# A change to a kernel

A Trainium2 kernel in raw Bass. Each change is traced through the code before it is run; then its result is given, and at the end why.

## The reference

~~~python
import numpy as np
import jax
import jax.numpy as jnp
def _softmax(x, axis=-1):
    return jax.nn.softmax(x, axis=axis)
def _gelu(x):
    return jax.nn.gelu(x, approximate=True)
def _silu(x):
    return jax.nn.silu(x)
def _sigmoid(x):
    return jax.nn.sigmoid(x)
def _layernorm(x, axis=-1, eps=1e-05):
    m = jnp.mean(x, axis=axis, keepdims=True)
    v = jnp.var(x, axis=axis, keepdims=True)
    return (x - m) / jnp.sqrt(v + eps)
def _scatter_add(tgt, idx, src, axis=0):
    return tgt.at[idx].add(src)
def _segment_sum(src, seg, n):
    return jax.ops.segment_sum(src, seg, n)
kernel_name = 'mk_seq_postln_d1_jaxref_r8_e421c1'
def setup_inputs(seed: int=0):
    np.random.seed(seed)
    _w = jnp.asarray
    def _L0_attn_setup():
        import jax, jax.numpy as jnp
        import numpy as np
        NEG_INF = -1e+30
        def rotary_pos_emb(x):
            B, T, H, D = x.shape
            exponents = (jnp.arange(0, D, 2)[:D // 2] // D).astype(jnp.float32)
            freqs = 1.0 / jnp.power(jnp.float32(1000.0), exponents)
            theta = jnp.arange(T, dtype=jnp.float32)[:, None] * freqs[None, :]
            cos = jnp.cos(theta)[None, :, None, :]
            sin = jnp.sin(theta)[None, :, None, :]
            xr = x.astype(jnp.float32).reshape(B, T, H, D // 2, 2)
            x0, x1 = (xr[..., 0], xr[..., 1])
            out = jnp.stack([x0 * cos - x1 * sin, x0 * sin + x1 * cos], axis=-1)
            return out.reshape(B, T, H, D).astype(x.dtype)
        def attention_fwd(x, wq, wk, wv, wo, n_heads=32):
            B, T, C = x.shape
            hd = C // n_heads
            xq = (x @ wq.T).reshape(B, T, n_heads, hd)
            xk = (x @ wk.T).reshape(B, T, n_heads, hd)
            xv = (x @ wv.T).reshape(B, T, n_heads, hd)
            xq = rotary_pos_emb(xq)
            xk = rotary_pos_emb(xk)
            scale = hd ** (-0.5)
            scores = jnp.einsum('bqhd,bkhd->bhqk', xq, xk) * scale
            causal = jnp.tril(jnp.ones((T, T), dtype=bool))
            scores = jnp.where(causal[None, None], scores, NEG_INF)
            probs = jax.nn.softmax(scores.astype(jnp.float32), axis=-1).astype(xq.dtype)
            out = jnp.einsum('bhqk,bkhd->bqhd', probs, xv).reshape(B, T, C)
            return out @ wo.T
        key = jax.random.key(seed)
        ks = jax.random.split(key, 5)
        B, T, C = (2, 256, 512)
        s = 0.02
        return {'x': jax.random.normal(ks[0], (B, T, C), jnp.float32), 'wq': jax.random.normal(ks[1], (C, C), jnp.float32) * s, 'wk': jax.random.normal(ks[2], (C, C), jnp.float32) * s, 'wv': jax.random.normal(ks[3], (C, C), jnp.float32) * s, 'wo': jax.random.normal(ks[4], (C, C), jnp.float32) * s}
    _L0_attn_in = _L0_attn_setup()
    def _L0_ffn_setup():
        import jax, jax.numpy as jnp
        import numpy as np
        HIDDEN = 512
        INTER = 1376
        def _ternary_quantize(w):
            scale = jnp.mean(jnp.abs(w))
            return jnp.clip(jnp.round(w / scale), -1.0, 1.0) * scale
        key = jax.random.key(seed)
        kx, kg, ku, kd = jax.random.split(key, 4)
        x = jax.random.normal(kx, (2, 256, HIDDEN), dtype=jnp.float32)
        w_gate = _ternary_quantize(jax.random.normal(kg, (INTER, HIDDEN), dtype=jnp.float32) * 0.02)
        w_up = _ternary_quantize(jax.random.normal(ku, (INTER, HIDDEN), dtype=jnp.float32) * 0.02)
        w_down = _ternary_quantize(jax.random.normal(kd, (HIDDEN, INTER), dtype=jnp.float32) * 0.02)
        return {'x': x, 'w_gate': w_gate, 'w_up': w_up, 'w_down': w_down}
    _L0_ffn_in = _L0_ffn_setup()
    _d = {'L0_attn_x': _L0_attn_in['x'], 'L0_attn_wq': _L0_attn_in['wq'], 'L0_attn_wk': _L0_attn_in['wk'], 'L0_attn_wv': _L0_attn_in['wv'], 'L0_attn_wo': _L0_attn_in['wo'], 'L0_ffn_w_gate': _L0_ffn_in['w_gate'], 'L0_ffn_w_up': _L0_ffn_in['w_up'], 'L0_ffn_w_down': _L0_ffn_in['w_down']}
    _x0 = _d['L0_attn_x']
    _d['L0_attn_x'] = jax.random.normal(jax.random.fold_in(jax.random.key(seed), 1), (4, 256, 512), dtype=_x0.dtype)
    del _x0
    return _d
def reference(L0_attn_x, L0_attn_wq, L0_attn_wk, L0_attn_wv, L0_attn_wo, L0_ffn_w_gate, L0_ffn_w_up, L0_ffn_w_down):
    def _L0_attn_ref(x, wq, wk, wv, wo):
        import jax, jax.numpy as jnp
        import numpy as np
        NEG_INF = -1e+30
        def rotary_pos_emb(x):
            B, T, H, D = x.shape
            exponents = (jnp.arange(0, D, 2)[:D // 2] // D).astype(jnp.float32)
            freqs = 1.0 / jnp.power(jnp.float32(1000.0), exponents)
            theta = jnp.arange(T, dtype=jnp.float32)[:, None] * freqs[None, :]
            cos = jnp.cos(theta)[None, :, None, :]
            sin = jnp.sin(theta)[None, :, None, :]
            xr = x.astype(jnp.float32).reshape(B, T, H, D // 2, 2)
            x0, x1 = (xr[..., 0], xr[..., 1])
            out = jnp.stack([x0 * cos - x1 * sin, x0 * sin + x1 * cos], axis=-1)
            return out.reshape(B, T, H, D).astype(x.dtype)
        def attention_fwd(x, wq, wk, wv, wo, n_heads=32):
            B, T, C = x.shape
            hd = C // n_heads
            xq = (x @ wq.T).reshape(B, T, n_heads, hd)
            xk = (x @ wk.T).reshape(B, T, n_heads, hd)
            xv = (x @ wv.T).reshape(B, T, n_heads, hd)
            xq = rotary_pos_emb(xq)
            xk = rotary_pos_emb(xk)
            scale = hd ** (-0.5)
            scores = jnp.einsum('bqhd,bkhd->bhqk', xq, xk) * scale
            causal = jnp.tril(jnp.ones((T, T), dtype=bool))
            scores = jnp.where(causal[None, None], scores, NEG_INF)
            probs = jax.nn.softmax(scores.astype(jnp.float32), axis=-1).astype(xq.dtype)
            out = jnp.einsum('bhqk,bkhd->bqhd', probs, xv).reshape(B, T, C)
            return out @ wo.T
        return attention_fwd(x, wq, wk, wv, wo)
    def _L0_ffn_ref(x, w_gate, w_up, w_down):
        import jax, jax.numpy as jnp
        import numpy as np
        HIDDEN = 512
        INTER = 1376
        def _ternary_quantize(w):
            scale = jnp.mean(jnp.abs(w))
            return jnp.clip(jnp.round(w / scale), -1.0, 1.0) * scale
        xf = x.astype(jnp.float32) / 128.0
        gate = jnp.einsum('bsh,ih->bsi', xf, w_gate)
        up = jnp.einsum('bsh,ih->bsi', xf, w_up)
        inter = jax.nn.silu(gate) * up
        inter_q = jnp.trunc(jnp.clip(inter * 128.0, -128.0, 127.0)).astype(jnp.int8)
        down = jnp.einsum('bsi,hi->bsh', inter_q.astype(jnp.float32), w_down)
        out = jnp.trunc(jnp.clip(down * 128.0, -128.0, 127.0)).astype(jnp.int8)
        return out
    x = L0_attn_x
    x = _layernorm(x + _L0_attn_ref(x, L0_attn_wq, L0_attn_wk, L0_attn_wv, L0_attn_wo), axis=-1)
    x = _layernorm(x + _L0_ffn_ref(x, L0_ffn_w_gate, L0_ffn_w_up, L0_ffn_w_down), axis=-1)
    return x
_drawn_inputs = setup_inputs
def setup_inputs(seed=0):
    import zlib
    import numpy as np
    out = dict(_drawn_inputs(seed))
    spreads = {}
    factors = {'L0_attn_wq': 8.0, 'L0_attn_wk': 7.902}
    for name, (base, spread) in spreads.items():
        noise = np.random.default_rng([zlib.crc32(name.encode()), seed]).standard_normal(out[name].shape)
        drawn = base * np.exp(spread * noise) if base else spread * noise
        out[name] = jnp.asarray(drawn.astype(out[name].dtype))
    for name, factor in factors.items():
        out[name] = (out[name] * factor).astype(out[name].dtype)
    return out
~~~

## The kernel

This version passes the check below. Parts that the changes do not touch are left out, as marked.

~~~python
import concourse.bass as bass
from concourse import mybir
from contextlib import ExitStack
F32 = mybir.dt.float32
F32R = mybir.dt.float32r
BF16 = mybir.dt.bfloat16
ALU = mybir.AluOpType
ACT = mybir.ActivationFunctionType
P = 128
B, T, C, H, D = 4, 256, 512, 32, 16
INTER = 1376
NI = -(-INTER // P)
NT = T // P
NTT = B * NT
NC = C // P
SW = 3 * P
BIG = 1.0e30
HUGE = 3.0e38
SLOT = 8 * D
SROWS = 6 * D
QPAIR = 2
OCT = 8
PAIRS = H // QPAIR
OCTS = H // OCT
NP = B * PAIRS
NO = B * OCTS
NQ = NP // 2
MCOLS = 72
MROWS = SROWS + 2 * OCT
Q_AT = (slice(0, 3), slice(3, 6, 2), slice(4, 5))
K_AT = (slice(2, 5), slice(1, 6, 4), slice(0, 1))
PIECE1, PIECE2 = 2, 5
QUARTER = 0.25
TO_HALVES = 2.0 ** 23 - 512
TO_WHOLES = 1024 - QUARTER
FROM_WHOLES = -(2.0 ** 23 + 512)
EPS = 1e-5
HALF = 512
NHALF = B * T // HALF
K_ID = 0
K_MASK = K_ID + P
K_ROT = K_MASK + 2 * P
K_HALF = K_ROT + 4 * NT
NK = K_HALF + 1
LAG_ST, LAG_PV, LAG_M = 7, 10, 5
STEPS = NP + LAG_PV - 1
R_PTS = 10
DENSE = [("proj", m, 0, (0, 1, 4, 5, 0, 1)[m], -1, 0) for m in range(6)] + [("proj", t, 1, 6 + t, -1, 0) for t in range(NT)]
for b in range(B):
    g = b * PAIRS
    if b:
        DENSE += [("outp", 1, b - 2, 1, g - 1, 2)] if b > 1 else []
    if b == 0:
        DENSE += [("proj", m, 1, m % 2, at, n) for m, at, n in ((2, 1, 3), (3, 4, 3), (4, 7, 4), (5, 11, 4))]
# ... lines 55 to 66 left out
PIECE_STEPS = (2, 3, 6, 10)
HALF1_STEPS = ({0: [0, 1], 1: [2, 3]}, {1: [0], 2: [1], 3: [2], 4: [3]})
SECOND_Q = (2, 3)
GU_STEPS = (3 * PAIRS - 1, 3 * PAIRS + 1, 3 * PAIRS + 8, 3 * PAIRS + 12)
EARLY = 2
DOWN = [(t, 0, C) for t in range(NTT - 1)] + [(NTT - 1, 0, C // 2), (NTT - 1, C // 2, C)]
def chunks(item):
    return NC if item[0] in ("proj", "outp", "gate", "up") else 1
def ended(g):
    return [i for i in DENSE if i[5] and i[4] + i[5] - 1 == g]
def split_at(g):
    return [b * OCTS + c for b in range(B) for c in range(OCTS) if (b + 1) * PAIRS + PIECE_STEPS[c] == g]
UNITS = [(0, c, 1) for c in range(NC)] + [(w, c, 2) for w in (1, 2, 3) for c in range(0, NC, 2)]
def layer(nc, xT, x, wqkvo, wgu, wd, consts, out):
    ctx = ExitStack()
    with ctx:
        def sb(name, shape, dt, where=ctx):
            return where.enter_context(nc.sbuf_tensor(name, shape, dt))
        K = sb("K", [P, NK], F32)
        ident = K[:, K_ID:K_ID + P]
        Y03 = sb("Y03", [P, 4 * C], F32)
        XH, XR, XL = [None] * 2, [None] * 2, [None] * 2
# ... lines 89 to 96 left out
        def weights(w):
            return ((WQH[:, 0, :, :], WQL[:, 0, :, :]), (WQH[:, 1, :, :], WQL[:, 1, :, :]), (WVH, WVL), (WOH, WOL))[w]
        def y_tile(t):
            return (Y03, Y47)[t // 4][:, (t % 4) * C:(t % 4 + 1) * C]
        ph1 = ctx.enter_context(ExitStack())
        WQH = sb("WQH", [P, 2, NC, C], F32R, ph1)
        WQL = sb("WQL", [P, 2, NC, C], F32R, ph1)
        WVH = sb("WVH", [P, NC, C], F32R, ph1)
        WVL = sb("WVL", [P, NC, C], F32R, ph1)
# ... lines 106 to 110 left out
        RQ = sb("RQ", [P, 4, C], F32, ph1)
        QS = sb("QS", [P, 2, NT, H // 2 * P], BF16, ph1)
        QT = [sb(f"QT{o}", [P, 2, OCT, T], BF16, ph1) for o in range(OCTS)]
        with ExitStack() as ph0:
            w_raw = sb("w_raw", [P, 4, NC, C], F32, ph0)
        PTS = sb("PTS", [P, R_PTS, SW], F32, ph1)
        ON = sb("ON", [P, NC, T], F32, ph1)
        OH = sb("OH", [P, NC, T], F32R, ph1)
        OL = sb("OL", [P, NC, T], F32R, ph1)
        OTT = sb("OTT", [P, 2, T], F32, ph1)
        OPK = sb("OPK", [P, T], F32, ph1)
        SM = sb("SM", [P, 3, SW], BF16, ph1)
        MT = sb("MT", [P, 2, T], BF16, ph1)
        V = sb("V", [P, 2, NT, H, 2 * D], F32, ph1)
        WOH = sb("WOH", [P, NC, C], F32R, ph1)
        WOL = sb("WOL", [P, NC, C], F32R, ph1)
        RES = sb("RES", [P, NT, C], F32, ph1)
        MP = sb("MP", [P, 2, NT, MCOLS], BF16, ph1)
        nb = sb("nb", [P, 2, NT, OCT], F32, ph1)
        identb = sb("identb", [P, NT, P], BF16, ph1)
        maskb = sb("maskb", [P, NT, P], BF16, ph1)
        rden = sb("rden", [P, 2, T // 32], F32, ph1)
        mv = sb("mv", [P, NT, 8], F32, ph1)
        st = sb("st", [P, NT, 6], F32, ph1)
        ph1.close()
        with ExitStack() as ph3:
            d_a = sb("d_a", [P, 2, C], F32, ph3)
            d_s = sb("d_s", [P, 2, C], F32, ph3)
            d_n = sb("d_n", [P, 2, 2, C], F32, ph3)
            z = sb("z", [P, 2, C], F32, ph3)
            o = sb("o", [P, 2, C], F32, ph3)
        NS = 4
        GH = sb("GH", [P, NS, 2 * NC * P], F32R)
        GL = sb("GL", [P, NS, 2 * NC * P], F32R)
        YH = [sb("YH0", [P, NC, HALF], F32R)]
        YL = [sb("YL0", [P, NC, HALF], F32R)]
# ... lines 147 to 156 left out
        IQ = sb("IQ", [P, NI * B * T], F32R)
        DH = sb("DH", [P, NI, C], F32R)
        DL = sb("DL", [P, NI, C], F32R)
        bank = [ctx.enter_context(nc.psum_tensor(f"bank{i}", [P, 512], F32)) for i in range(4)]
        s_pair = ctx.enter_context(nc.psum_tensor("s_pair", [P, 2, 512], F32))
        st_pair = ctx.enter_context(nc.psum_tensor("st_pair", [P, 2, 512], F32))
        bank += [s_pair[:, 0, :], s_pair[:, 1, :], st_pair[:, 0, :], st_pair[:, 1, :]]
        bAV = bank[2]
        bS = (bank[4], bank[5], bank[3])
        bD, bG, bU = bank[2:4], bank[4:6], bank[6:8]
        bAhead = bank[3]
        def down_bank(j):
            return bank[2 + j % 3]
        names = """w_in0 w_in1 w_in2 w_in3 w_in4 w_in5 w_in6 w_in7 w_in8 w_in9 k_in x_in0 x_in1 x_in2 x_in3 xh0 xl0 xl1 xt_in0 xt_in1 xn_in gu_in0 gu_in1 wd_in0 wd_in1
                   ident mask pads v_init w_hi w_lo xh xl
                   proj vals t1 rope hi rest mid lo v_sb stk00 stk01 stk02 stk03 stk10 stk11 stk12 stk13 stk20 stk21 stk22 stk23 stk30 stk31 stk32 stk33 sc mx mp0 mp mt_t mt_c mq0 mq1 stt pr pv tt rd pk on oh ol yp
                   res ln_dve ln_var ln_rstd y_out yt yh yl
                   gu_hi gu_lo wd_hi wd_lo g_mm u_mm gu_out sil uv f_clip f_abs f_sgn f_whole iq
                   dn o_abs o_sgn o_half o_whole o_cut o_sum z_st z_mv z_var z_rstd z_out stored0 stored1""".split()
        S = {n: ctx.enter_context(nc.semaphore("s_" + n)) for n in names}
        block = ctx.enter_context(nc.Block())
        def wait(eng, name, value):
            if not (isinstance(value, int) and value <= 0):
                eng.wait_ge(S[name], value)
        def slots(n, m, half, at):
            a, t = divmod(m, NT)
            return QS[:, a, t, :].rearrange("p (h k d) -> p h k d", k=8, d=D)[:, :, at, :]
        def by_block(tile):
            return tile.rearrange("p a (k n) -> p a k n", n=2 * D)
        def normalise_packed(eng):
            r = rden[:, :, :].rearrange("p a (k o) -> p a k o", o=1).broadcast_to((P, 2, T // 32, D))
            return eng.tensor_tensor(OPK[:, :].rearrange("p (k a d) -> p a k d", a=2, d=D), by_block(OTT[:, :, :])[:, :, :, 0:D], r, ALU.mult)
        def max_slots(r):
            return MP[:, r, :, 0:2 * OCT].rearrange("p t (k h) -> p t k h", k=2)
        def rotated(m, half):
            heads = slice(half * (H // 2), (half + 1) * (H // 2))
            return RQ[:, m, :].rearrange("p (h o d) -> p h o d", o=1, d=D)[:, heads, :, :]
        @block.sync
        def _(sp):
            def load_xt(b):
                wait(sp, "proj", (b - 1) * 4)
                wait(sp, "vals", (b - 1) * NT)
                sp.dma_start(XR[b % 2][:, :, :], xT[b].rearrange("(c p) t -> p c t", p=P)).then_inc(S[f"xt_in{b % 2}"], 16)
            def load_xn(b):
                wait(sp, "y_out", b * NT)
                sp.dma_start(RES[:, :, :], x[b].rearrange("(t p) c -> p t c", p=P)).then_inc(S["xn_in"], 16)
            def stacks(k):
                b, o = divmod(k, OCTS)
                wait(sp, "stt", OCT * (k - OCTS) + OCT)
                for a in range(2):
                    for t in range(NT):
                        sp.wait_ge(S["lo"], b * 8 + (o // 2) * 4 + a * NT + t + 1)
                        sp.dma_start_transpose(QT[o][:, a, :, t * P:(t + 1) * P],
                                               QS[:, a, t, (o % 2) * OCT * P:(o % 2 + 1) * OCT * P]).then_inc(S[f"stk{o}{a * NT + t}"], 16)
            def load_gu(i, slot):
                sp.wait_ge(S["proj"], 4 * (B - 1))
                sp.wait_ge(S["vals"], NT * (B - 1))
                wait(sp, "gu_lo", i - 1)
                sp.dma_start(gu_raw[:, slot, :], wgu[bass.ds(i, 1)].rearrange("o p n -> p (o n)")).then_inc(S[f"gu_in{slot}"], 16)
            def load_wd(i, slot):
                wait(sp, "wd_lo", i - 1)
                sp.dma_start(wd_raw[:, slot, :], wd[bass.ds(i, 1)].rearrange("o p n -> p (o n)")).then_inc(S[f"wd_in{slot}"], 16)
# ... lines 219 to 265 left out
        def _(pool):
            nc.gpsimd.memset(T1[:, 0, :], 0.0).then_inc(S["v_init"], 1)
            for i in range(2):
                nc.gpsimd.memset(V[:, i, :, :, :], 0.0).then_inc(S["v_init"], 1)
                pool.wait_ge(S["v_init"], 2 * i + 2)
                nc.gpsimd.memset(V[:, i, :, :, D:D + 1], 1.0).then_inc(S["v_init"], 1)
            def split_gu(i, raw, slot):
                pool.wait_ge(S["gu_hi"], i + 1)
                nc.gpsimd.tensor_tensor(GL[:, slot, :], gu_raw[:, raw, :], GH[:, slot, :].bitcast(F32), ALU.subtract).then_inc(S["gu_lo"], 1)
            def split_wd(i, slot):
                pool.wait_ge(S["wd_hi"], i + 1)
                at = bass.ds(i, 1)
                nc.gpsimd.tensor_tensor(DL[:, at, :].rearrange("p o n -> p (o n)"), wd_raw[:, slot, :],
                                        DH[:, at, :].rearrange("p o n -> p (o n)").bitcast(F32), ALU.subtract).then_inc(S["wd_lo"], 1)
            def x_lo(n):
                pool.wait_ge(S["xh"], n)
                nc.gpsimd.tensor_tensor(XL[n % 2][:, :, :], XR[n % 2][:, :, :], XH[n % 2][:, :, :].bitcast(F32), ALU.subtract).then_inc(S["xl"], 1)
            def rest(n, half, m):
                pool.wait_ge(S["hi"], n * 8 + half * 4 + m + 1)
                nc.gpsimd.tensor_tensor(rotated(m, half), rotated(m, half), slots(n, m, half, slice(PIECE1, PIECE1 + 1)), ALU.subtract).then_inc(S["rest"], 1)
            def third_piece(n, half, m):
                pool.wait_ge(S["mid"], n * 8 + half * 4 + m + 1)
                at = (Q_AT, K_AT)[m // NT][2]
                nc.gpsimd.tensor_tensor(slots(n, m, half, at), rotated(m, half), slots(n, m, half, slice(PIECE2, PIECE2 + 1)), ALU.subtract).then_inc(S["lo"], 1)
            def rstd(n, t):
                pool.wait_ge(S["ln_var"], n * NT + t + 1)
                nc.gpsimd.tensor_tensor(mv[:, t, 3:4], mv[:, t, 2:3], K[:, K_HALF:K_HALF + 1], ALU.pow).then_inc(S["ln_rstd"], 1)
            def normalise(o):
                pool.wait_ge(S["rd"], o + 1)
                wait(pool, "on", o)
                normalise_packed(nc.gpsimd).then_inc(S["pk"], 1)
            def chan_lo(o):
                c = o % OCTS
                pool.wait_ge(S["oh"], o + 1)
                nc.gpsimd.tensor_tensor(OL[:, c, :], ON[:, c, :], OH[:, c, :].bitcast(F32), ALU.subtract).then_inc(S["ol"], 1)
            rest(0, 0, 0)
            rest(0, 0, 1)
            third_piece(0, 0, 0)
            third_piece(0, 0, 1)
            for m in (2, 3):
                rest(0, 0, m)
                third_piece(0, 0, m)
            for g in range(STEPS):
                b, s = divmod(g, PAIRS)
                if b < B:
                    for m in HALF1_STEPS[b > 0].get(s, []):
                        rest(b, 1, m)
                        if m:
                            third_piece(b, 1, m - 1)
                        if m == 3:
                            third_piece(b, 1, m)
                if b + 1 < B:
                    for m in {9: [0], 10: [1], 11: [2], 12: [3]}.get(s, []):
                        rest(b + 1, 0, m)
# ... lines 320 to 349 left out
            for t in range(NTT):
                pool.wait_ge(S["z_var"], t + 1)
                nc.gpsimd.tensor_tensor(mz[:, t % 2, 3:4], mz[:, t % 2, 2:3], K[:, K_HALF:K_HALF + 1], ALU.pow).then_inc(S["z_rstd"], 1)
        @block.scalar
        def _(act):
            def w_hi(u):
                w, c, n = UNITS[u]
                act.wait_ge(S[f"w_in{u}"], 16)
                nc.scalar.activation(weights(w)[0][:, c:c + n, :], w_raw[:, w, c:c + n, :], ACT.Copy).then_inc(S["w_hi"], 1)
            def x_hi_first(c):
                act.wait_ge(S[f"x_in{c}"], 16)
                nc.scalar.activation(XH[0][:, c, :], XR[0][:, c, :], ACT.Copy).then_inc(S["xh0"], 1)
            def x_hi(n):
                act.wait_ge(S[f"xt_in{n % 2}"], (n + 1) // 2 * 16)
                wait(act, "proj", (n - 1) * 4)
                wait(act, "vals", (n - 1) * NT)
                nc.scalar.activation(XH[n % 2][:, :, :], XR[n % 2][:, :, :], ACT.Copy).then_inc(S["xh"], 1)
            def sine(n, m, at):
                a, t = divmod(m, NT)
                act.wait_ge(S["proj"], n * 4 + m + 1)
                wait(act, "rope", n * 4 + m - 1)
                sin = K[:, K_ROT + 4 * t + 2 * a + 1:K_ROT + 4 * t + 2 * a + 2]
                nc.scalar.activation(T1[:, m % 2, :], bank[at][:, :], ACT.Copy, scale=sin).then_inc(S["t1"], 1)
            def values(n, t, at):
                act.wait_ge(S["vals"], n * NT + t + 1)
                wait(act, "pv", (n - 1) * (H // 4))
                act.wait_ge(S["v_init"], 5)
                nc.scalar.activation(V[:, n % 2, t, :, 0:D], bank[at][:, :].rearrange("p (h d) -> p h d", d=D), ACT.Copy).then_inc(S["v_sb"], 1)
            def first_piece(n, half, m):
                act.wait_ge(S["rope"], n * 4 + m + 1)
                for i in range(2):
                    wait(act, f"stk{i}{m}" if half else f"stk{2 + i}{m}", 16 * (n + half))
                at = (Q_AT, K_AT)[m // NT][0]
                nc.scalar.activation(slots(n, m, half, at), rotated(m, half).broadcast_to((P, H // 2, 3, D)), ACT.Copy).then_inc(S["hi"], 1)
            def second_piece(n, half, m):
                act.wait_ge(S["rest"], n * 8 + half * 4 + m + 1)
                at = (Q_AT, K_AT)[m // NT][1]
                nc.scalar.activation(slots(n, m, half, at), rotated(m, half).broadcast_to((P, H // 2, 2, D)), ACT.Copy).then_inc(S["mid"], 1)
            def max_out(g):
                act.wait_ge(S["mt_t"], g + 1)
                wait(act, f"mq{g % 2}", 16 * (g // 2))
                nc.scalar.activation(MT[0:2 * OCT, g % 2, :], bAV[0:2 * OCT, T:2 * T], ACT.Copy).then_inc(S["mt_c"], 1)
            def max_rows(g):
                act.wait_ge(S["mt_c"], g + 1)
                act.dma_start(QT[g % OCTS][SROWS:MROWS, 0, :, :],
                              MT[0:2 * OCT, g % 2, :].rearrange("p (o t) -> p o t", o=1).broadcast_to((2 * OCT, OCT, T))).then_inc(S[f"mq{g % 2}"], 16)
            def exps(p, half):
                wait(act, "pv", (2 * p - R_PTS) // 4 + 1)
                act.wait_ge(S["stt"], 2 * p + half + 1)
                nc.scalar.activation(PTS[:, (2 * p + half) % R_PTS, :], st_pair[:, half, 0:SW], ACT.Exp, scale=-1.0).then_inc(S["pr"], 1)
            def chan_hi(o):
                n, c = divmod(o, OCTS)
                act.wait_ge(S["on"], o + 1)
                wait(act, "yp", n * NT)
                nc.scalar.activation(OH[:, c, :], ON[:, c, :], ACT.Copy).then_inc(S["oh"], 1)
            def y_hi(t, at):
                half, r = divmod(t, NTT // NHALF)
                act.wait_ge(S["yt"], t + 1)
                act.wait_ge(S["vals"], NT * B)
                nc.scalar.activation(YH[half][:, :, r * P:(r + 1) * P], bank[at][:, :].rearrange("p (c t) -> p c t", c=NC), ACT.Copy).then_inc(S["yh"], 1)
            def evacuate(item):
                kind, n, b, at = item[:4]
# ... lines 412 to 417 left out
                elif kind == "gate":
                    act.wait_ge(S["g_mm"], n + 1)
                    act.wait_ge(S["lo"], 8 * B)
                    nc.scalar.activation(f_sil[:, n, :], bank[at][:, :], ACT.Copy).then_inc(S["gu_out"], 1)
                elif kind == "up":
                    act.wait_ge(S["u_mm"], n + 1)
                    for i in range(OCTS):
                        for m in range(2 * NT):
                            act.wait_ge(S[f"stk{i}{m}"], 16 * B)
                    nc.scalar.activation(f_v[:, n, :], bank[at][:, :], ACT.Copy).then_inc(S["gu_out"], 1)
            def split_gu(i, raw, slot, used):
                act.wait_ge(S[f"gu_in{raw}"], (i - raw) * 8 + 16)
                if isinstance(i, int) and i < NS:
                    act.wait_ge(S["proj"], 4 * B)
                wait(act, "u_mm", used)
                nc.scalar.activation(GH[:, slot, :], gu_raw[:, raw, :], ACT.Copy).then_inc(S["gu_hi"], 1)
            def split_wd(i, slot):
                act.wait_ge(S[f"wd_in{slot}"], (i - slot) * 8 + 16)
                nc.scalar.activation(DH[:, bass.ds(i, 1), :].rearrange("p o n -> p (o n)"), wd_raw[:, slot, :], ACT.Copy).then_inc(S["wd_hi"], 1)
            for c in range(NC):
                act.dma_start(w_raw[:, 0, c, :], wqkvo[0, c * P:(c + 1) * P]).then_inc(S[f"w_in{c}"], 16)
            for c in range(NC):
                x_hi_first(c)
                w_hi(c)
            w_hi(4)
            w_hi(5)
            act.wait_ge(S["k_in"], 16)
            for name, dst, at in (("ident", identb, K_ID), ("mask", maskb, K_MASK + P)):
                twice = K[:, at:at + P].rearrange("p (o k) -> p o k", o=1).broadcast_to((P, NT, P))
                nc.scalar.activation(dst[:, :, :], twice, ACT.Copy).then_inc(S[name], 1)
            sine(0, 0, DENSE[0][3])
            w_hi(6)
            first_piece(0, 0, 0)
            sine(0, 1, DENSE[1][3])
            w_hi(7)
            first_piece(0, 0, 1)
            sine(0, 2, DENSE[2][3])
            second_piece(0, 0, 0)
            second_piece(0, 0, 1)
# ... lines 457 to 515 left out
            def magnitude_and_sign(n):
                act.wait_ge(S["f_clip"], n + 1)
                nc.scalar.activation(f_a[:, :], f_c[:, :], ACT.Abs).then_inc(S["f_abs"], 1)
                nc.scalar.activation(f_s[:, :], f_c[:, :], ACT.Sign).then_inc(S["f_sgn"], 1)
# ... lines 520 to 561 left out
        def _(dve):
            def w_lo(u):
                w, c, n = UNITS[u]
                dve.wait_ge(S["w_hi"], u + 1)
                c = slice(c, c + n)
                hi, lo = (m[:, c, :] for m in weights(w))
                nc.vector.tensor_tensor(lo, w_raw[:, w, c, :], hi.bitcast(F32), ALU.subtract).then_inc(S["w_lo"], 1)
# ... lines 569 to 580 left out
            def maximum(p):
                g, u = divmod(2 * p, OCT)
                if u == 0:
                    wait(dve, "mp", g - 1)
                for half in range(2):
                    dve.wait_ge(S["sc"], 2 * p + half + 1)
                    for t, cols in ((0, slice(0, P)), (1, slice(P, SW))):
                        above = K[:, K_MASK + P:K_MASK + 2 * P] if t == 0 else K[:, K_MASK:K_MASK + 2 * P]
                        last = nc.vector.tensor_tensor_reduce(out=SM[:, (2 * p + half) % 3, cols], in0=bS[(2 * p + half) % 3][:, cols], in1=above, scale=1.0, scalar=HUGE,
                                                              op0=ALU.add, op1=ALU.min, accum_out=nb[:, g % 2, t, u + half:u + half + 1])
                    last.then_inc(S["mx"], 1)
            def max_pieces(g):
                dve.wait_ge(S["mx"], OCT * g + OCT)
                dve.wait_ge(S["pads"], 3)
                wait(dve, "mt_t", g - 1)
                r, slot = g % 2, max_slots(g % 2)
                nc.vector.tensor_scalar(slot[:, :, 0, :], nb[:, r, :, :], -1.0, None, ALU.mult).then_inc(S["mp0"], 1)
                dve.wait_ge(S["mp0"], g + 1)
                nc.vector.scalar_tensor_tensor(out=slot[:, :, 1, :], in0=nb[:, r, :, :], scalar=-1.0, in1=slot[:, :, 0, :],
                                               op0=ALU.mult, op1=ALU.subtract).then_inc(S["mp"], 1)
            def quad_to_tokens(q):
                o, odd = divmod(q, 2)
                dve.wait_ge(S["pv"], q + 1)
                wait(dve, "pk", o)
                nc.vector.transpose(OTT[:, odd, :], bAV[:, 0:T]).then_inc(S["tt"], 1)
                if odd:
                    dve.wait_ge(S["tt"], q + 1)
                    nc.vector.reciprocal(rden[:, :, :], by_block(OTT[:, :, :])[:, :, :, D]).then_inc(S["rd"], 1)
            def normalise_last():
                dve.wait_ge(S["rd"], NO)
                wait(dve, "on", NO - 1)
                normalise_packed(nc.vector).then_inc(S["pk"], 1)
            def octet_to_channels(o):
                dve.wait_ge(S["pk"], o + 1)
                wait(dve, "ol", o - OCTS + 1)
                nc.vector.transpose(ON[:, o % OCTS, :], OPK[:, :]).then_inc(S["on"], 1)
            def chan_lo_last():
                o, c = NO - 1, OCTS - 1
                dve.wait_ge(S["oh"], o + 1)
                dve.wait_ge(S["ol"], o)
                nc.vector.tensor_tensor(OL[:, c, :], ON[:, c, :], OH[:, c, :].bitcast(F32), ALU.subtract).then_inc(S["ol"], 1)
            def residual(n, t, at):
                dve.wait_ge(S["xn_in"], n * 16 + 16)
                dve.wait_ge(S["yp"], n * NT + t + 1)
                nc.vector.tensor_tensor(RES[:, t, :], bank[at][:, :], RES[:, t, :], ALU.add).then_inc(S["res"], 1)
                dve.wait_ge(S["res"], n * NT + t + 1)
                nc.vector.bn_stats(st[:, t, :], RES[:, t, :]).then_inc(S["ln_dve"], 1)
                dve.wait_ge(S["ln_dve"], n * 2 * NT + 2 * t + 1)
                nc.vector.bn_aggr(mv[:, t, 0:2], st[:, t, :]).then_inc(S["ln_dve"], 1)
                dve.wait_ge(S["ln_dve"], n * 2 * NT + 2 * t + 2)
                nc.vector.tensor_scalar(mv[:, t, 2:3], mv[:, t, 1:2], EPS, None, ALU.add).then_inc(S["ln_var"], 1)
            def layernorm(n, t):
                dve.wait_ge(S["ln_rstd"], n * NT + t + 1)
                nc.vector.tensor_scalar(y_tile(n * NT + t), RES[:, t, :], mv[:, t, 0:1], mv[:, t, 3:4],
                                        ALU.subtract, ALU.mult).then_inc(S["y_out"], 1)
            def y_lo(t, at):
                half, r = divmod(t, NTT // NHALF)
                dve.wait_ge(S["yh"], t + 1)
                nc.vector.tensor_tensor(YL[half][:, :, r * P:(r + 1) * P], bank[at][:, :].rearrange("p (c t) -> p c t", c=NC),
                                        YH[half][:, :, r * P:(r + 1) * P].bitcast(F32), ALU.subtract).then_inc(S["yl"], 1)
            def use(item):
                kind, n, b, at = item[:4]
                if kind == "proj" and n < 4:
                    rotate(b, n, at)
                elif kind == "outp":
                    residual(b, n, at)
                elif kind == "yt":
                    y_lo(n, at)
            strips = QS[:, :, :, :].rearrange("p a t (h k) -> p (a t) h k", k=P)
            nc.vector.memset(strips[:, :, :, SROWS:P], 0.0).then_inc(S["pads"], 1)
            dve.wait_ge(S["pads"], 1)
            own = QS[:, 1, :, :].rearrange("p t (o h k) -> p t o h k", h=OCT, k=P)
            for h in range(OCT):
                last = nc.vector.memset(own[:, :, :, h, SROWS + h:SROWS + h + OCT + 1:OCT], 1.0)
            last.then_inc(S["pads"], 1)
            nc.vector.memset(MP[:, :, :, :], 0.0).then_inc(S["pads"], 1)
            for c in range(NC):
                dve.wait_ge(S["xh0"], c + 1)
                nc.vector.tensor_tensor(XL[0][:, c, :], XR[0][:, c, :], XH[0][:, c, :].bitcast(F32), ALU.subtract).then_inc(S["xl0"], 1)
                w_lo(c)
            w_lo(4)
            w_lo(5)
            dve.wait_ge(S["k_in"], 16)
            rotate(0, 0, DENSE[0][3])
# ... lines 665 to 668 left out
            rotate(0, 3, DENSE[3][3])
            dve.wait_ge(S["xh"], 1)
            nc.vector.tensor_tensor(XL[1][:, :, :], XR[1][:, :, :], XH[1][:, :, :].bitcast(F32), ALU.subtract).then_inc(S["xl1"], 1)
            w_lo(8)
            w_lo(9)
            dve.wait_ge(S["w_lo"], len(UNITS))
            for g in range(STEPS):
                b, s = divmod(g, PAIRS)
# ... lines 677 to 690 left out
            def silu_up(n, slot, v):
                early = isinstance(n, int) and n < EARLY
                dve.wait_ge(S["sil"], n + 1)
                dve.wait_ge(S["gu_out" if early else "u_mm"], 2 * n + 2 if early else n + 1)
                nc.vector.tensor_tensor(f_v[:, v, :], f_sil[:, slot, :], f_v[:, v, :] if early else bU[slot][:, :], ALU.mult).then_inc(S["uv"], 1)
            def whole(src, halves, wholes, sem, count):
                nc.vector.tensor_scalar(halves, src, -QUARTER, TO_HALVES, ALU.add, ALU.add).then_inc(S[sem], 1)
                dve.wait_ge(S[sem], count + 1)
                nc.vector.tensor_scalar(wholes, halves, TO_WHOLES, FROM_WHOLES, ALU.add, ALU.add).then_inc(S[sem], 1)
                dve.wait_ge(S[sem], count + 2)
            def truncate(n, at, v):
                dve.wait_ge(S["uv"], n + 1)
                nc.vector.tensor_scalar(f_c[:, :], f_v[:, v, :], -128.0, 127.0, ALU.max, ALU.min).then_inc(S["f_clip"], 1)
                dve.wait_ge(S["f_abs"], n + 1)
                whole(f_a[:, :], f_n[:, 0, :], f_n[:, 1, :], "f_whole", n * 2)
                dve.wait_ge(S["f_sgn"], n + 1)
                nc.vector.tensor_tensor(IQ[:, bass.ds(at, HALF)], f_n[:, 1, :], f_s[:, :], ALU.mult).then_inc(S["iq"], 1)
# ... lines 708 to 736 left out
            def second_layernorm(t, parts):
                r = t % 2
                dve.wait_ge(S["z_rstd"], t + 1)
                if t >= 2:
                    dve.wait_ge(S[f"stored{r}"], 16 * (t // 2))
                for first, end in parts:
                    nc.vector.tensor_scalar(o[:, r, first:end], z[:, r, first:end], mz[:, r, 0:1], mz[:, r, 3:4], ALU.subtract, ALU.mult).then_inc(S["z_out"], 1)
# ... lines 744 to 767 left out
        def _(pe):
            def product(dst, c, ah, al, bh, bl):
                nc.tensor.matmul(dst, ah, bh, start=(c == 0), stop=False)
                nc.tensor.matmul(dst, ah, bl, start=False, stop=False)
                return nc.tensor.matmul(dst, al, bh, start=False, stop=(c == NC - 1))
            def wait_read(item):
                name, n, b = item[:3]
                sem, count = {"proj": ("rope", 4 * b + n + 1) if n < 4 else ("v_sb", NT * b + n - 3), "outp": ("res", NT * b + n + 1),
                              "yt": ("yl", n + 1), "gate": ("gu_out", 2 * n + 1), "up": ("gu_out", 2 * n + 2)}[name]
                pe.wait_ge(S[sem], count)
            def bank_free(item):
                before = [i for i in DENSE[:DENSE.index(item)] if i[3] == item[3]]
                if before:
                    wait_read(before[-1])
            def weights_by_y(dst, slot, k, c, half):
                wh, wl = (m[:, slot, :].rearrange("p (k c n) -> p k c n", k=2, c=NC) for m in (GH, GL))
                return product(dst[:, :], c, wh[:, k, c, :], wl[:, k, c, :], YH[half][:, c, :], YL[half][:, c, :])
            def strips(dst, slot, k, which):
                for c in which:
                    last = weights_by_y(dst, slot, k, c, 0)
                return last
            def ahead(cols):
                wh, wl = (m[:, 0, :].rearrange("p (k c n) -> p k c n", k=2, c=NC) for m in (GH, GL))
                for c in range(NC):
                    last = product(bAhead[:, cols], c, wh[:, 0, c, :], wl[:, 0, c, :], YH[1][:, c, cols], YL[1][:, c, cols])
                return last
            def dense(item, c):
                what, n, m, at = item[:4]
                dst = bank[at]
                if c == 0:
                    bank_free(item)
                if what == "proj":
                    w, t = divmod(n, NT)
                    if m == 0:
                        pe.wait_ge(S["xl0"], c + 1)
                    elif c == 0 and m == 1:
                        pe.wait_ge(S["xl1"], 1)
                    elif c == 0:
                        pe.wait_ge(S["xl"], m - 1)
                    pe.wait_ge(S["w_lo"], c + 1 if w == 0 else NC + 2 * (w - 1) + c // 2 + 1)
                    tok = slice(t * P, (t + 1) * P)
                    last = product(dst[:, :], c, XH[m % 2][:, c, tok], XL[m % 2][:, c, tok], weights(w)[0][:, c, :], weights(w)[1][:, c, :])
                    done = "proj" if w < 2 else "vals"
                elif what == "outp":
                    if c == 0:
                        pe.wait_ge(S["w_lo"], NC + 6)
                    pe.wait_ge(S["ol"], m * OCTS + c + 1)
                    tok = slice(n * P, (n + 1) * P)
                    last = product(dst[:, :], c, OH[:, c, tok], OL[:, c, tok], WOH[:, c, :], WOL[:, c, :])
                    done = "yp"
                elif what in ("gate", "up"):
                    if c == 0:
                        pe.wait_ge(S["gu_lo"], n + 1)
                        pe.wait_ge(S["yl"], NTT // 2)
                    last = weights_by_y(dst, n, what == "up", c, 0)
                    done = "g_mm" if what == "gate" else "u_mm"
                else:
                    pe.wait_ge(S["y_out"], n + 1)
                    for i in range(NC):
                        last = nc.tensor.transpose(dst[:, i * P:(i + 1) * P], y_tile(n)[:, i * P:(i + 1) * P], ident)
                    done = "yt"
                if c == chunks(item) - 1:
                    last.then_inc(S[done], 1)
            def maxima(g):
                pe.wait_ge(S["mp"], g + 1)
                wait(pe, "tt", 2 * g - 2)
                for t in range(NT):
                    last = nc.tensor.matmul(bAV[0:MCOLS, T + t * P:T + (t + 1) * P], MP[:, g % 2, t, :], identb[:, 0, :], start=True, stop=True)
                last.then_inc(S["mt_t"], 1)
            def scores(p):
                b, j = divmod(p, PAIRS)
                o = j // 4
                if j % 4 == 0:
                    for m in range(2 * NT):
                        pe.wait_ge(S[f"stk{o}{m}"], 16 * (b + 1))
                for half in range(2):
                    wait(pe, "mx", 2 * p + half - 2)
                    q = QT[o][0:SROWS, 0, (2 * j + half) % OCT, :]
                    k = QT[o][0:SROWS, 1, (2 * j + half) % OCT, :]
                    to = bS[(2 * p + half) % 3]
                    nc.tensor.matmul(to[:, 0:P], q[:, 0:P], k[:, 0:P], start=True, stop=True)
                    nc.tensor.matmul(to[:, P:SW], q[:, P:T], k[:, 0:T], start=True, stop=True).then_inc(S["sc"], 1)
            def shifted(p):
                b, j = divmod(p, PAIRS)
                g = p // 4
                if p == 0:
                    pe.wait_ge(S["rope"], 4 + NT)
                if p % 4 == 0:
                    pe.wait_ge(S[f"mq{g % 2}"], 16 * (g // 2 + 1))
                for half in range(2):
                    wait(pe, "pr", 2 * p + half - 1)
                    q = QT[g % OCTS][0:MROWS, 0, (2 * j + half) % OCT, :]
                    k = QT[g % OCTS][0:MROWS, 1, (2 * j + half) % OCT, :]
                    to = st_pair[:, half, :]
                    nc.tensor.matmul(to[:, 0:T], maskb[:, 0, :], identb[:, :, :], start=True, stop=False)
                    nc.tensor.matmul(to[:, P:T], k[:, P:T], q[:, P:T], start=False, stop=False)
                    nc.tensor.matmul(to[:, 0:P], k[:, 0:P], q[:, 0:P], start=False, stop=True)
                    nc.tensor.matmul(to[:, T:SW], k[:, 0:P], q[:, P:T], start=True, stop=True).then_inc(S["stt"], 1)
            def pv(q):
                b, g = divmod(q, H // 4)
                wait(pe, "tt", q)
                wait(pe, "mt_c", min((2 * q + LAG_PV - LAG_M) // 4 + 1, NO))
                pe.wait_ge(S["pr"], 4 * q + 4)
                if g == 0:
                    pe.wait_ge(S["v_sb"], b * NT + NT)
                for key, to, blocks in ((0, slice(0, T), slice(0, 3, 2)), (1, slice(P, T), slice(1, 2))):
                    for r in range(4):
                        probs = PTS[:, (4 * q + r) % R_PTS, :].rearrange("p (k q) -> p k q", q=P)[:, blocks, :]
                        last = nc.tensor.matmul(bAV[32 * r:32 * r + 32, to], V[:, b % 2, key, 4 * g + r, :], probs,
                                                start=(key == 0), stop=(key == 1))
                last.then_inc(S["pv"], 1)
            def gate(n, i, slot, half, bank):
                pe.wait_ge(S["gu_lo"], i + 1)
                if not (isinstance(n, int) and n < 4):
                    pe.wait_ge(S["sil"], n - 1)
                for c in range(NC):
                    last = weights_by_y(bG[bank], slot, 0, c, half)
                last.then_inc(S["g_mm"], 1)
            def up(n, slot, half, bank):
                if not (isinstance(n, int) and n < 4):
                    pe.wait_ge(S["uv"], n - 1)
                for c in range(NC):
                    last = weights_by_y(bU[bank], slot, 1, c, half)
                last.then_inc(S["u_mm"], 1)
            pe.wait_ge(S["v_init"], 1)
            for n in (C, C // 2, C // 2, C // 4):
                nc.tensor.matmul(st_pair[:, 0, 0:n], T1[:, 0, 0:P], T1[:, 0, 0:n], start=True, stop=True)
            for w in range(2):
                for c in range(NC):
                    for item in DENSE[w * NT:(w + 1) * NT]:
                        dense(item, c)
            for item in DENSE[2 * NT:4 * NT]:
                for c in range(NC):
                    dense(item, c)
            pe.wait_ge(S["ident"], 1)
            pe.wait_ge(S["mask"], 1)
            for at in (2, 3):
                wait_read(DENSE[at])
            last_outp = DENSE[-4:-2]
            for g in range(STEPS):
                if g < NP:
                    scores(g)
                if LAG_M <= g <= NP + 1 and (g - LAG_M) % 4 == 0:
                    maxima((g - LAG_M) // 4)
                if LAG_ST <= g < NP + LAG_ST:
# ... lines 913 to 920 left out
                if g in (NP + 1, NP + 2):
                    pe.wait_ge(S["mx"], 2 * NP)
                    pe.wait_ge(S["gu_lo"], 3)
                    last = strips(bG[0], 2, 0, (0, 1) if g == NP + 1 else (2, 3))
                    if g == NP + 2:
                        last.then_inc(S["g_mm"], 1)
                if g == NP + 4:
                    pe.wait_ge(S["gu_lo"], 4)
# ... lines 929 to 932 left out
            for item in last_outp:
                dense(item, 2)
            strips(bG[1], 3, 0, (1, 2, 3)).then_inc(S["g_mm"], 1)
            for item in last_outp:
                dense(item, 3)
            pe.wait_ge(S["pr"], 2 * NP)
            strips(bU[0], 2, 1, range(NC)).then_inc(S["u_mm"], 1)
            strips(bU[1], 3, 1, (0, 1, 2))
            dense(DENSE[-2], 0)
            strips(bU[1], 3, 1, (3,)).then_inc(S["u_mm"], 1)
            dense(DENSE[-1], 0)
            pe.wait_ge(S["yl"], NTT - 2)
            ahead(slice(0, HALF // 2))
            pe.wait_ge(S["yl"], NTT)
            for n in range(NS, 2 * NS):
                if n == NS:
                    ahead(slice(HALF // 2, HALF)).then_inc(S["g_mm"], 1)
                else:
                    gate(n, n - NS, n - NS, 1, n % 2)
# ... lines 952 to 976 left out
def kernel(**inputs):
# ... lines 978 to 980 left out
    def pairs_apart(w):
        return w.reshape(H, D // 2, 2, C).transpose(0, 2, 1, 3).reshape(C, C)
    def padded(w):
        return np.concatenate([w, np.zeros((NI * P - INTER, C), w.dtype)])
# ... lines 985 to 1002 left out
    for name, v in (("xT", xs.transpose(0, 2, 1)), ("x", xs), ("wqkvo", wqkvo), ("wgu", gu), ("wd", wd), ("consts", k)):
        v = np.ascontiguousarray(v)
        arrays[name] = v
        args.append(nc.dram_tensor(name, v.shape, mybir.dt.from_np(v.dtype), kind="ExternalInput").ap())
    args.append(nc.dram_tensor("out", (B * T, C), F32, kind="ExternalOutput").ap())
# ... lines 1008 to 1011 left out
~~~

## The check

Each version is built for the chip and then run in the instruction-level simulator with its race detector on. The run must end, and the outputs must be finite and agree with the reference within bounds. A version can fail by a data race, a semaphore race, a deadlock, NaN or inf, wrong values, a read of memory that it has not written, or a refusal by the build. The simulator fills memory that was never written with NaN and refuses most reads of bytes that still belong to an earlier tile.

## Change 1, to the kernel above

~~~diff
--- before.py
+++ after.py
@@ -42,7 +42,7 @@
 K_ROT = K_MASK + 2 * P
 K_HALF = K_ROT + 4 * NT
 NK = K_HALF + 1
-LAG_ST, LAG_PV, LAG_M = 7, 10, 5
+LAG_ST, LAG_CUT, LAG_PV, LAG_M = 7, 8, 10, 5
 STEPS = NP + LAG_PV - 1
 R_PTS = 10
 DENSE = [("proj", m, 0, (0, 1, 4, 5, 0, 1)[m], -1, 0) for m in range(6)] + [("proj", t, 1, 6 + t, -1, 0) for t in range(NT)]
@@ -127,8 +127,7 @@
         RES = sb("RES", [P, NT, C], F32, ph1)
         MP = sb("MP", [P, 2, NT, MCOLS], BF16, ph1)
         nb = sb("nb", [P, 2, NT, OCT], F32, ph1)
-        identb = sb("identb", [P, NT, P], BF16, ph1)
-        maskb = sb("maskb", [P, NT, P], BF16, ph1)
+        identb = sb("identb", [P, P], BF16, ph1)
         rden = sb("rden", [P, 2, T // 32], F32, ph1)
         mv = sb("mv", [P, NT, 8], F32, ph1)
         st = sb("st", [P, NT, 6], F32, ph1)
@@ -168,8 +167,8 @@
         def down_bank(j):
             return bank[2 + j % 3]
         names = """w_in0 w_in1 w_in2 w_in3 w_in4 w_in5 w_in6 w_in7 w_in8 w_in9 k_in x_in0 x_in1 x_in2 x_in3 xh0 xl0 xl1 xt_in0 xt_in1 xn_in gu_in0 gu_in1 wd_in0 wd_in1
-                   ident mask pads v_init w_hi w_lo xh xl
-                   proj vals t1 rope hi rest mid lo v_sb stk00 stk01 stk02 stk03 stk10 stk11 stk12 stk13 stk20 stk21 stk22 stk23 stk30 stk31 stk32 stk33 sc mx mp0 mp mt_t mt_c mq0 mq1 stt pr pv tt rd pk on oh ol yp
+                   ident pads v_init w_hi w_lo xh xl
+                   proj vals t1 rope hi rest mid lo v_sb stk00 stk01 stk02 stk03 stk10 stk11 stk12 stk13 stk20 stk21 stk22 stk23 stk30 stk31 stk32 stk33 sc mx mp0 mp mt_t mt_c mq0 mq1 stt pr cut pv tt rd pk on oh ol yp
                    res ln_dve ln_var ln_rstd y_out yt yh yl
                    gu_hi gu_lo wd_hi wd_lo g_mm u_mm gu_out sil uv f_clip f_abs f_sgn f_whole iq
                    dn o_abs o_sgn o_half o_whole o_cut o_sum z_st z_mv z_var z_rstd z_out stored0 stored1""".split()
@@ -290,6 +289,10 @@
             def rstd(n, t):
                 pool.wait_ge(S["ln_var"], n * NT + t + 1)
                 nc.gpsimd.tensor_tensor(mv[:, t, 3:4], mv[:, t, 2:3], K[:, K_HALF:K_HALF + 1], ALU.pow).then_inc(S["ln_rstd"], 1)
+            def cut(h):
+                pool.wait_ge(S["pr"], h + 1)
+                own = PTS[:, h % R_PTS, :].rearrange("p (k q) -> p k q", q=P)[:, 0:3:2, :]
+                nc.gpsimd.affine_select(own, own, [[0, 2], [1, P]], ALU.is_ge, zero, base=0, channel_multiplier=-1).then_inc(S["cut"], 1)
             def normalise(o):
                 pool.wait_ge(S["rd"], o + 1)
                 wait(pool, "on", o)
@@ -298,6 +301,7 @@
                 c = o % OCTS
                 pool.wait_ge(S["oh"], o + 1)
                 nc.gpsimd.tensor_tensor(OL[:, c, :], ON[:, c, :], OH[:, c, :].bitcast(F32), ALU.subtract).then_inc(S["ol"], 1)
+            zero = nc.gpsimd.to_reg(0.0)
             rest(0, 0, 0)
             rest(0, 0, 1)
             third_piece(0, 0, 0)
@@ -307,6 +311,9 @@
                 third_piece(0, 0, m)
             for g in range(STEPS):
                 b, s = divmod(g, PAIRS)
+                if LAG_CUT <= g < NP + LAG_CUT:
+                    for half in range(2):
+                        cut(2 * (g - LAG_CUT) + half)
                 if b < B:
                     for m in HALF1_STEPS[b > 0].get(s, []):
                         rest(b, 1, m)
@@ -442,9 +449,7 @@
             w_hi(4)
             w_hi(5)
             act.wait_ge(S["k_in"], 16)
-            for name, dst, at in (("ident", identb, K_ID), ("mask", maskb, K_MASK + P)):
-                twice = K[:, at:at + P].rearrange("p (o k) -> p o k", o=1).broadcast_to((P, NT, P))
-                nc.scalar.activation(dst[:, :, :], twice, ACT.Copy).then_inc(S[name], 1)
+            nc.scalar.activation(identb[:, :], ident, ACT.Copy).then_inc(S["ident"], 1)
             sine(0, 0, DENSE[0][3])
             w_hi(6)
             first_piece(0, 0, 0)
@@ -832,7 +837,7 @@
                 pe.wait_ge(S["mp"], g + 1)
                 wait(pe, "tt", 2 * g - 2)
                 for t in range(NT):
-                    last = nc.tensor.matmul(bAV[0:MCOLS, T + t * P:T + (t + 1) * P], MP[:, g % 2, t, :], identb[:, 0, :], start=True, stop=True)
+                    last = nc.tensor.matmul(bAV[0:MCOLS, T + t * P:T + (t + 1) * P], MP[:, g % 2, t, :], identb[:, :], start=True, stop=True)
                 last.then_inc(S["mt_t"], 1)
             def scores(p):
                 b, j = divmod(p, PAIRS)
@@ -859,20 +864,18 @@
                     q = QT[g % OCTS][0:MROWS, 0, (2 * j + half) % OCT, :]
                     k = QT[g % OCTS][0:MROWS, 1, (2 * j + half) % OCT, :]
                     to = st_pair[:, half, :]
-                    nc.tensor.matmul(to[:, 0:T], maskb[:, 0, :], identb[:, :, :], start=True, stop=False)
-                    nc.tensor.matmul(to[:, P:T], k[:, P:T], q[:, P:T], start=False, stop=False)
-                    nc.tensor.matmul(to[:, 0:P], k[:, 0:P], q[:, 0:P], start=False, stop=True)
-                    nc.tensor.matmul(to[:, T:SW], k[:, 0:P], q[:, P:T], start=True, stop=True).then_inc(S["stt"], 1)
+                    nc.tensor.matmul(to[:, 0:T], k[:, 0:P], q[:, 0:T], start=True, stop=True)
+                    nc.tensor.matmul(to[:, T:SW], k[:, P:T], q[:, P:T], start=True, stop=True).then_inc(S["stt"], 1)
             def pv(q):
                 b, g = divmod(q, H // 4)
                 wait(pe, "tt", q)
                 wait(pe, "mt_c", min((2 * q + LAG_PV - LAG_M) // 4 + 1, NO))
-                pe.wait_ge(S["pr"], 4 * q + 4)
+                pe.wait_ge(S["cut"], 4 * q + 4)
                 if g == 0:
                     pe.wait_ge(S["v_sb"], b * NT + NT)
-                for key, to, blocks in ((0, slice(0, T), slice(0, 3, 2)), (1, slice(P, T), slice(1, 2))):
+                for key, to, at in ((0, slice(0, T), slice(0, T)), (1, slice(P, T), slice(T, SW))):
                     for r in range(4):
-                        probs = PTS[:, (4 * q + r) % R_PTS, :].rearrange("p (k q) -> p k q", q=P)[:, blocks, :]
+                        probs = PTS[:, (4 * q + r) % R_PTS, at]
                         last = nc.tensor.matmul(bAV[32 * r:32 * r + 32, to], V[:, b % 2, key, 4 * g + r, :], probs,
                                                 start=(key == 0), stop=(key == 1))
                 last.then_inc(S["pv"], 1)
@@ -900,7 +903,6 @@
                 for c in range(NC):
                     dense(item, c)
             pe.wait_ge(S["ident"], 1)
-            pe.wait_ge(S["mask"], 1)
             for at in (2, 3):
                 wait_read(DENSE[at])
             last_outp = DENSE[-4:-2]
~~~

### Trace

1. The diff in order.
- `LAG_CUT` = 8 is added.
- `identb` becomes [P, P] BF16 and `maskb` goes. At 512 bytes per partition each, 768 bytes go, and `rden`, `mv`, `st` move down.
- Semaphore `mask` goes and `cut` comes.
- Pool gains `cut(h)`, the register `zero`, and two cuts per step from g = 8.
- ACT makes one `identb` copy instead of two doubled ones.
- `maxima` takes `identb[:, :]`.
- `shifted` drops the mask matmul and writes columns 0:T from key block 0 and T:SW from key block 1.
- `pv` waits on `cut` and reads contiguous columns of `PTS`.
- PE loses its wait on `mask`.

2. Layout. The old st columns were (k0,q0), (k1,q1), (k0,q1). The new ones are 0:P = (k0,q0), P:T = (k0,q1), T:SW = (k1,q1). `exps` copies 0:SW in the same order. `pv` key 0 reads `PTS` 0:256 into bAV 0:T; key 1 reads 256:384 into P:T. Both have matching widths and queries. The diagonal blocks are now 0 and 2, which is what `[:, 0:3:2, :]` picks. This is consistent.

3. PSUM flags in `shifted`. Is a partial sum lost by the second `start=True`? The Trainium skill's PSUM page says such a matmul clears bits over the bank, not data. The first matmul is a finished group, and nothing adds to 0:T afterwards. The result is 256 + 128 = 384 columns in one bank, all written. In `pv`, key 0 starts 0:T and key 1 adds to P:T with `start=False`, as before.

4. The predicate. Partitions of `PTS` are keys and the free index is the query. Pattern `[[0, 2], [1, P]]` with `channel_multiplier=-1` and base 0 gives q − p, and `is_ge` keeps key ≤ query. Block (k1,q1) uses the same local offsets, so it is right too. Block (k0,q1) is fully allowed and untouched. The operand is SBUF, so the ban on Pool touching PSUM is not met. The pattern has two free dims, as the view does. The Trainium skill does not say how the fill register is taken; `zero` is made before the first cut.

5. Values. Is an uncut entry harmful before the cut? `nb` comes from the scores in `bS` through the DVE mask in K, which is unchanged, so the maximum is over allowed keys only. A masked key then gives exp(score − max), which may be above 1. Score spread: q std is about 0.16·22.6 = 3.6, k the same, and 16 products times 0.25 give about 13. Early queries, above all query 0 with one allowed key, can see differences of 50 to 70. Overflow of fp32 needs about 88.7, reachable only in a rare tail over 128 head-and-batch pairs, perhaps one chance in six. Even then `affine_select` is a selection, not a product, so an inf would be replaced by 0 before `pv`. A residual risk remains if infinities on the way are reported.

6. Ordering of `PTS`. `cut(h)` waits `pr` ≥ h+1, so exp h is done. `pv(q)` waits `cut` ≥ 4q+4: heads 4q..4q+3 are cut, and through that wait `pr` is covered for the uncut block. Slot reuse: `exps(5)` writes slot 0 after `pv` ≥ 0//4+1 = 1, and `pv(0)` followed cut 4. For p = 7, slots 4 and 5 held heads 4 and 5 of `pv(1)`; (14−10)//4+1 = 2. A middle trip, p = 33: 56//4+1 = 15, and heads 56, 57 belong to `pv(14)`. Each reuse follows the cut through `pv`.

7. Does dropping `pr` from `pv` free `st_pair` too early? `shifted` still has `wait(pe, "pr", 2 * p + half - 1)`, and the later bU strips keep `pr` ≥ 2·NP. That holds.

8. Counts at the ends. First cut at g = 8 handles heads 0, 1; the last at g = NP+7 = 71 handles 126, 127. STEPS = 73, so g reaches 72. Total 128 = 4·31+4, what the last `pv` needs. Taking `pv(q)` at g = 2q+10 from `LAG_PV`, its last pair is g−9, cut at Pool step g−1.

9. Deadlock. Pool step g now waits for exps of pair g−8, whose `shifted` is at PE step g−1. PE step g−1 needs `lo` for octets whose Pool work is at earlier steps: half 1 finishes at s = 3 or 4 and is wanted at s = 8; the next batch's half 0 starts at s = 9 to 12 and is wanted at 16. The cycle to fear is ACT waiting on `rest` of Pool step g before issuing exps of pair g−8. The ACT loop is left out; with `shifted` seven steps behind, exps at g−7 would come a step sooner. No printed line closes a cycle.

10. `identb` and removed waits. PE keeps `ident` ≥ 1, which covers `identb` and, through ACT's `k_in`, the fp32 identity. `maxima` takes 128 columns, fitting [P, P]. No printed use of `maskb` or `S["mask"]` survives.

11. Space shrinks. `rden`, `mv`, `st` shift by 768 bytes; the declarations of the late buffers are partly left out. The late buffers laid over `PTS` need its last user, now Pool, to be finished; any wait on `pv` covers that.

12. Weighing. The riskiest new access is the in-place cut of `PTS`, closed by `pe.wait_ge(S["cut"], 4 * q + 4)` and the `pv` wait in `exps`. Remaining doubts are an inf before selection and the unseen ACT order. Neither is certain, so a pass is forecast.

Verdict before the run: it passes the check (chance of passing: 75 in 100).

### Result

The version produced NaN or inf.

~~~text
NonfiniteError: dt.float32@st_pair_set:[[1024, 128], [1, 384]]_acted has 54 nonfinite elements, 0.10986328125%
~~~

## Trying a fix

Step 5 found the overflow but judged it a rare tail: 54 of 128 × 384 `st_pair` entries leave `exps` nonfinite before `cut` can select them away. `nb` bounds allowed keys only. A repair must bound masked keys in the shift too, without adding back the mask matmul. The constant mask likely takes `BIG`.

~~~diff
--- before.py
+++ after.py
@@ -15,5 +15,5 @@
 NC = C // P
 SW = 3 * P
-BIG = 1.0e30
+BIG = 84.0
 HUGE = 3.0e38
 SLOT = 8 * D
~~~

The shift becomes the larger of the allowed maximum and the masked maximum less 84, so no exponent passes 84, below 88.7. Allowed terms only share a common factor, which the division removes. Risks: a masked score some 160 or more above the allowed maximum would starve the denominator, and the mask's use of `BIG` rests on left-out lines. Counts, space and ordering stay as they are, so a pass is likely. Chance of passing: 80 in 100.

The patched version produced NaN or inf.

~~~text
NonfiniteError: rden has 32 nonfinite elements, 0.09765625%
~~~

### A second try, on top of the first

The run shows that the first try stopped the overflow but its patch fell short: the nonfinite tensor is now `rden`, with 32 elements. `rden` is `nc.vector.reciprocal` of the column of ones' sums, so some sums were zero. The masked minimum plus 84 had won in `nb`, and where masked scores exceed the allowed maximum by much more than 160, every allowed exponential underflows. No finite cap in the shift serves both ends. `BIG` must return to 1.0e30, and masked entries must be bounded separately. `st_pair` holds maximum minus score, so allowed entries are at least zero but for rounding, while masked ones may be far below. A floor applied before Exp bounds only the latter. ACT itself is the place, since it needs no new wait across engines: Relu of the entry plus one, using the ones in `V`, then Exp in place.

~~~diff
--- before.py
+++ after.py
@@ -15,5 +15,5 @@
 NC = C // P
 SW = 3 * P
-BIG = 84.0
+BIG = 1.0e30
 HUGE = 3.0e38
 SLOT = 8 * D
@@ -168,5 +168,5 @@
             return bank[2 + j % 3]
         names = """w_in0 w_in1 w_in2 w_in3 w_in4 w_in5 w_in6 w_in7 w_in8 w_in9 k_in x_in0 x_in1 x_in2 x_in3 xh0 xl0 xl1 xt_in0 xt_in1 xn_in gu_in0 gu_in1 wd_in0 wd_in1
-                   ident pads v_init w_hi w_lo xh xl
+                   ident pads v_init w_hi w_lo xh xl floor
                    proj vals t1 rope hi rest mid lo v_sb stk00 stk01 stk02 stk03 stk10 stk11 stk12 stk13 stk20 stk21 stk22 stk23 stk30 stk31 stk32 stk33 sc mx mp0 mp mt_t mt_c mq0 mq1 stt pr cut pv tt rd pk on oh ol yp
                    res ln_dve ln_var ln_rstd y_out yt yh yl
@@ -404,5 +404,9 @@
                 wait(act, "pv", (2 * p - R_PTS) // 4 + 1)
                 act.wait_ge(S["stt"], 2 * p + half + 1)
-                nc.scalar.activation(PTS[:, (2 * p + half) % R_PTS, :], st_pair[:, half, 0:SW], ACT.Exp, scale=-1.0).then_inc(S["pr"], 1)
+                act.wait_ge(S["v_init"], 5)
+                probs = PTS[:, (2 * p + half) % R_PTS, :]
+                nc.scalar.activation(probs, st_pair[:, half, 0:SW], ACT.Relu, bias=V[:, 0, 0, 0, D:D + 1]).then_inc(S["floor"], 1)
+                act.wait_ge(S["floor"], 2 * p + half + 1)
+                nc.scalar.activation(probs, probs, ACT.Exp, scale=-1.0).then_inc(S["pr"], 1)
             def chan_hi(o):
                 n, c = divmod(o, OCTS)
~~~

Exp now sees arguments of at most zero, so it cannot overflow at any score. The best allowed key gives about exp(-1), so its sum stays positive, and the common factor cancels in the division. The extra unit leaves room for rounding in the two bf16 pieces. `floor` counts one per half and is awaited on ACT itself, so no cycle is added. Risks are a left-out user of these lines and the bias operand's form. Chance of passing: 85 in 100.

The patched version passed the check.

The run confirms that nothing nonfinite remains and that the values agree; it was not run on a chip. The patch cures the fault: Relu keeps every argument of Exp at zero or below, whatever the score. It costs one more ACT instruction per half, with a wait on `floor`, and a little rounding in the added one. The second try said that it needs no new wait across engines, but `exps` also gains `act.wait_ge(S["v_init"], 5)`, a wait on Pool. It closes no cycle, because Pool raises `v_init` to 5 at the head of its program, where it waits only on itself. The first try guessed that the left-out mask takes `BIG`. The 32 elements of its message are 0.09765625% of 32768, which is 128 × 2 × 8 × 16, the size of `rden` as `normalise_packed` broadcasts it over `D`. They fit two sums counted 16 times each, and such a sum need not be exactly zero, since the reciprocal of a small enough subnormal is also infinite. Elsewhere `cut` and the shorter `shifted` stay.

## Why change 1 failed

The rule comes from the check: no output may be nonfinite, and the simulator also stops at a nonfinite result of `ACT.Exp` on the way, so a selection in `cut` after `pr` comes too late.

Before the change, `maskb` times `identb` pushed masked entries up by the mask's value, and `ACT.Exp` with `scale=-1.0` gave 0 for them. That product was the only upper bound on their exponentials.

The first try showed a second rule: a softmax shift must leave each row's best allowed term above underflow. A shift raised by masked scores bounds them at the allowed keys' cost, and where the two lie far enough apart the sum is 0, or so small that its reciprocal is not finite. Masked entries then need a bound apart from the shift.

On a chip the inf would arise likewise. `affine_select` is meant to replace the entry rather than multiply it, so harm there is unclear, and it was not run.

The trace in hindsight. Step 5 saw the place and let it go: "reachable only in a rare tail", "perhaps one chance in six", and "an inf would be replaced by 0 before `pv`". Two things were assumed.

First, the tail was weighed as 128 head-and-batch draws with differences of 50 to 70. Each pair has many masked entries, 127 for query 0 alone in the first diagonal block, and query and key norms vary, so 50 to 70 was no ceiling. The first try repeated the slip with a larger figure: it named some 160 as a risk but forecast a pass, and sums still became too small to invert. Entries of one query share its maximum, so overflows can come in clusters. No message fixes which queries were hit.

Second, a later select was taken to excuse an inf, although the check lists "NaN or inf" as a failure of its own, beside "wrong values". The printed lines suffice: the mask matmul is gone, `exps` is unchanged, and no line bounds a masked score by the allowed maximum.

Step 12 then called the inf a mere doubt. The layout, the predicate, the counts of `cut` and the slot reuse recount correctly, and the patched version keeps those lines. Two slips did no harm: in step 9, half 1 of the first batch finishes at s = 1, not 3 (`HALF1_STEPS`), and in step 11 the last user of `PTS` is still PE in `pv`, which follows the cut, not Pool.

To carry over. When a causal mask moves from before an exponential to after it, check that masked inputs still have an upper bound: a maximum over allowed keys gives none, and a later select, though it may replace the entry, does not excuse an inf already written where the check stops at one. Bound them by construction, not by an estimate of how far scores spread.
